# A change to a kernel

A Trainium2 kernel in raw Bass. Each change is traced through the code before it is run; then its result is given, and at the end why.

## The inputs

From the reference program:

~~~python
kernel_name = 'mk_lm_tower_d2_tok_ids512_r4_0eac89'
~~~

The reference program's inputs, by name, type and shape:

~~~text
x: int32 [8, 1024]
L0_tok_bin_embeddings: float32 [51, 128]
L0_tok_w1: float32 [1, 128]
L0_tok_b1: float32 [128]
L0_tok_w2: float32 [128, 128]
L0_tok_b2: float32 [128]
L0_attn_ln1_g: float32 [128]
L0_attn_ln1_b: float32 [128]
L0_attn_ln2_g: float32 [128]
L0_attn_ln2_b: float32 [128]
L0_attn_time_decay: float32 [128]
L0_attn_tm_q: float32 [1, 1, 128]
L0_attn_tm_k: float32 [1, 1, 128]
L0_attn_tm_v: float32 [1, 1, 128]
L0_attn_tm_g: float32 [1, 1, 128]
L0_attn_Wq: float32 [128, 128]
L0_attn_Wk: float32 [128, 128]
L0_attn_Wv: float32 [128, 128]
L0_attn_Wg: float32 [128, 128]
L0_attn_Wo: float32 [128, 128]
L0_attn_rms_scale: float32 [128]
L0_attn_W1: float32 [512, 128]
L0_attn_W2: float32 [128, 512]
L0_ffn_Wr: float32 [128, 8]
L0_ffn_W1: float32 [8, 128, 512]
L0_ffn_b1: float32 [8, 512]
L0_ffn_W2: float32 [8, 512, 128]
L0_ffn_b2: float32 [8, 128]
L1_attn_Lambda_re: float32 [128, 64]
L1_attn_Lambda_im: float32 [128, 64]
L1_attn_P: float32 [128, 64, 2]
L1_attn_B: float32 [128, 64, 2]
L1_attn_C: float32 [128, 64, 2]
L1_attn_D: float32 [128]
L1_attn_log_step: float32 [128]
L1_ffn_gate_w: float32 [4, 128]
L1_ffn_thr_w: float32 [1, 128]
L1_ffn_fc1_w: float32 [4, 128, 128]
L1_ffn_lora_A: float32 [4, 128, 16]
L1_ffn_lora_B: float32 [4, 16, 128]
L1_ffn_fc2_w: float32 [4, 128, 128]
~~~

## The kernel

This version passes the check below. Parts that the changes do not touch are left out, as marked.

~~~python
import numpy as np
import concourse.bass as bass
from concourse import mybir
from contextlib import ExitStack
F32 = mybir.dt.float32
I32 = mybir.dt.int32
U32 = mybir.dt.uint32
ALU = mybir.AluOpType
ACT = mybir.ActivationFunctionType
AX = mybir.AxisListType
P = 128
BATCH, SEQ, D = 8, 1024, 128
TILES = SEQ // P
NT = BATCH * TILES
TOK = BATCH * SEQ
HALF = 512
BINS = 51
class Steps:
    def __init__(self, eng, sem, i=0, per=0):
        self.eng, self.sem, self.base, self.per, self.n = eng, sem, i * per, per, 0
    def link(self, ins):
        ins.then_inc(self.sem, 1)
        self.n += 1
        self.eng.wait_ge(self.sem, self.base + self.n)
# ... lines 25 to 28 left out
    def __init__(self, nc, ctx, tag, banks=None):
        self.nc, self.ctx, self.tag, self.banks, self.used, self.sems = nc, ctx, tag, banks, 0, []
        ctx.callback(USED.extend, self.sems)
    def sb(self, name, shape, dt=F32):
        return self.ctx.enter_context(self.nc.sbuf_tensor(f"{self.tag}_{name}", shape, dt))
    def ps(self, shape=(P, HALF)):
        bank = self.banks[:, self.used, 0:int(np.prod(shape[1:]))]
# ... lines 36 to 39 left out
    def sem(self, name):
        self.sems.append(self.nc.alloc_semaphore(f"{self.tag}_{name}"))
        return self.sems[-1]
# ... lines 43 to 63 left out
def guess_root(nc, act, dst, var, s_out, s_act, n):
    nc.scalar.activation(dst[:, :], var[:, :], ACT.Ln).then_inc(s_act, 1)
    act.wait_ge(s_act, n + 1)
    nc.scalar.activation(dst[:, :], dst[:, :], ACT.Exp, scale=-0.5).then_inc(s_out, 1)
def refine_root(nc, st, r, var, tmp):
    TT = nc.vector.tensor_tensor
# ... lines 70 to 81 left out
def row_stats(nc, k, stats, mean, rstd, tag):
    with ExitStack() as ctx:
        m = Mem(nc, ctx, tag, k["banks"])
        var, sq = m.sb("var", [P, NT]), m.sb("sq", [P, NT])
        s_dve, s_var, s_guess, s_act = m.sem("dve"), m.sem("var"), m.sem("guess"), m.sem("act")
        with nc.Block() as block:
            @block.vector
            def _(dve):
                st = Steps(dve, s_dve)
                merge_stats(nc, st, stats[:, :, :], mean[:, :], sq[:, :], var[:, :]).then_inc(s_var, 1)
# ... lines 92 to 98 left out
def load_constants(nc, w, k):
    with ExitStack() as ctx:
        m = Mem(nc, ctx, "ld", k["banks"])
        s_in, s_ps, s_cp = m.sem("in"), m.sem("turned"), m.sem("copied")
# ... lines 103 to 119 left out
        with nc.Block() as block:
            @block.sync
            def _(sp):
                j = 0
                for src, n in loads:
                    sp.dma_start(raw[0:src.shape[0], j:j + n, :], src).then_inc(s_in, 16)
                    j += n
                sp.wait_ge(s_id, 4)
                sp.dma_start(k["bins"][0:BINS, 0:P], w["L0_tok_bin_embeddings"]).then_inc(s_in, 16)
                sp.dma_start(k["bins"][64:64 + BINS, P:2 * P], w["L0_tok_bin_embeddings"]).then_inc(s_in, 16)
                sp.wait_ge(s_in, 16 * (len(loads) + nvec + 2))
            @block.scalar
            def _(act):
                for j, n in enumerate(vectors):
                    nc.scalar.dma_start(raw[j:j + 1, len(jobs), :], w[n].rearrange("(a c) -> a c", a=1)).then_inc(s_in, 16)
                for j, n in enumerate(tms):
                    nc.scalar.dma_start(raw[len(vectors) + j:len(vectors) + j + 1, len(jobs), :],
                                        w[n].rearrange("a b c -> (a b) c")).then_inc(s_in, 16)
# ... lines 138 to 149 left out
            def _(pe):
                pe.wait_ge(s_id, 5)
                pe.wait_ge(s_in, 16 * (len(loads) + nvec + 2))
# ... lines 153 to 157 left out
            def _(dve):
                for j, (n, dst) in enumerate(every):
                    dve.wait_ge(s_ps, j + 1)
                    nc.vector.tensor_copy(dst, rows[j % 2][:, 0:n]).then_inc(s_cp, 1)
def embed_tokens(nc, w, k, H, stats):
    with ExitStack() as ctx:
# ... lines 164 to 181 left out
        inv = [m.sb(f"inv{u}", [P, 4]) for u in range(2)]
# ... lines 183 to 186 left out
        s_in, s_f, s_w, s_wc = m.sem("in"), m.sem("float"), m.sem("weights"), m.sem("wcopied")
# ... lines 188 to 190 left out
        s_dve, s_dve2 = m.sem("dve"), m.sem("dve2")
        NG = TOK // HALF
        with nc.Block() as block:
            @block.sync
            def _(sp):
                sp.dma_start(til_i[:, :], w["x"].rearrange("b (t c) -> (b t) c", c=P)).then_inc(s_in, 16)
                sp.dma_start(w1[:, :], w["L0_tok_w1"].rearrange("a c -> c a")).then_inc(s_in, 16)
                sp.dma_start(w2[:, :], w["L0_tok_w2"]).then_inc(s_in, 16)
                sp.dma_start(b2[:, :], w["L0_tok_b2"].rearrange("(c a) -> c a", a=1)).then_inc(s_in, 16)
                x = w["x"].rearrange("b (t c) -> (b t) c", t=1).rearrange("(a b) c -> a (b c)", a=1)
                for c in range(4):
                    part = slice(TOK // 4 * c, TOK // 4 * c + TOK // 4)
                    sp.dma_start(tok[:, part], x[:, part].broadcast_to([P, TOK // 4])).then_inc(s_tok[c], 16)
            @block.tensor
            def _(pe):
                pe.wait_ge(s_f, 1)
# ... lines 207 to 242 left out
            def _(act):
# ... lines 244 to 249 left out
                def keep_turned(g, u):
                    act.wait_ge(s_pT, g + 1)
                    nc.scalar.copy(pT[u][:, :], pp[u][:, 0:2 * P]).then_inc(s_pTc, 1)
                def keep(g, u):
                    act.wait_ge(s_emb, g + 1)
                    nc.scalar.copy(H[:, bass.ds(g * 4, 4), :], pe_[u][:, :].rearrange("p (s d) -> p s d", s=4)).then_inc(s_out, 1)
                act.wait_ge(s_in, 64)
# ... lines 257 to 273 left out
            def _(dve):
# ... lines 275 to 277 left out
                dve.wait_ge(s_in, 64)
                nc.vector.tensor_copy(til_f[:, :], til_i[:, :]).then_inc(s_f, 1)
# ... lines 280 to 287 left out
                def shift(g, u):
# ... lines 289 to 293 left out
                    nc.vector.tensor_tensor(ex[u][:, :, 1:BINS], ex[u][:, :, 1:BINS], spread(mx[u][:, :], BINS - 1),
                                            ALU.subtract).then_inc(s_sub, 1)
# ... lines 296 to 321 left out
    k["banks"] = m.ctx.enter_context(nc.psum_tensor("banks", [P, 8, HALF], F32))
# ... lines 323 to 333 left out
NL = len(LEVELS)
NEAR = LEVELS[-1]
UNIT = 2 * P
# ... lines 337 to 347 left out
def double_stats(nc, k, stats, mean, rstd, rstd2):
    with ExitStack() as ctx:
        m = Mem(nc, ctx, "dst", k["banks"])
        var, sq, var2 = (m.sb(n, [P, NT]) for n in ("var", "sq", "var2"))
        s_dve, s_var, s_out = m.sem("dve"), m.sem("var"), m.sem("guess")
        s_act = m.sem("act")
        TT, TS = nc.vector.tensor_tensor, nc.vector.tensor_scalar
# ... lines 355 to 379 left out
def attention(nc, w, k, H, X2, mean, rstd, stats):
    with ExitStack() as ctx:
# ... lines 382 to 400 left out
        kc, qc = m.sb("kc", [P, NL, SEQ // 2]), m.sb("qc", [P, NL, SEQ // 2])
# ... lines 402 to 412 left out
        PS = k["banks"]
# ... lines 414 to 423 left out
        with nc.Block() as block:
            @block.sync
            def _(sp):
                for dst, src in ((see, "c_see"), (heads, "c_heads"), (pick, "c_pick"), (up, "c_up"), (down, "c_down")):
                    sp.dma_start(dst[:, :], w[src]).then_inc(S["in"], 16)
                sp.wait_ge(S["in"], 80)
            @block.gpsimd
            def _(pool):
                TT = nc.gpsimd.tensor_tensor
                def mix(b, first):
                    pool.wait_ge(S["hs"], 2 * b + 2)
                    TT(diff, hs[:, 1:SEQ + 1], hs[:, 0:SEQ], ALU.subtract).then_inc(S["diff"], 1)
                    pool.wait_ge(S["ssv"], b + 1)
                    TT(root[:, :], ssv[:, :], half[:, :], ALU.pow).then_inc(S["root"], 1)
                def operands(b, first):
# ... lines 439 to 447 left out
                    ins.then_inc(S["kc"], 1)
# ... lines 449 to 458 left out
            def _(act):
# ... lines 460 to 476 left out
                def operands(b, first):
                    act.wait_ge(S["v"], b + 1)
                    nc.scalar.copy(flat(v), two_banks(2)).then_inc(S["vsb"], 1)
                    act.wait_ge(S["vT"], b + 1)
                    nc.scalar.copy(vT[:, :], two_banks(6)).then_inc(S["vTsb"], 1)
# ... lines 482 to 487 left out
                    for n, (name, b0, lo, hi) in enumerate((("vc01", 2, 0, 2), ("vc23", 6, 2, 4), ("vc4", 0, 4, 5))):
                        act.wait_ge(S[name], b + 1)
                        nc.scalar.copy(vc[:, lo:hi, :, :].rearrange("p a b c -> p (a b c)"), two_banks(b0, HALF * (hi - lo))).then_inc(S["vcsb"], 1)
                    act.wait_ge(S["kt"], b + 1)
                    nc.scalar.copy(flat(kendT), two_banks(2, P * (TILES - 1))).then_inc(S["ktsb"], 1)
# ... lines 493 to 504 left out
            def _(pe):
# ... lines 506 to 601 left out
                def values(k_):
                    g, (lo, hi) = k_ // 2, STEP[k_ % 2]
                    dst = PS[:, 4 + g // 2, UNIT * (g % 2):UNIT * (g % 2) + UNIT]
# ... lines 605 to 611 left out
                def core(b, first, last):
                    pe.wait_ge(S["kc"], b + 1)
# ... lines 614 to 656 left out
            def _(dve):
                TT, TS, STT = nc.vector.tensor_tensor, nc.vector.tensor_scalar, nc.vector.scalar_tensor_tensor
                def mix_part(st, b, k_):
                    if k_ == 0:
                        for t in range(TILES):
                            n = b * TILES + t
                            TS(X2[:, n, :], H[:, n, :], mean[:, bass.ds(n, 1)], rstd[:, bass.ds(n, 1)], ALU.subtract, ALU.mult)
                            ins = TS(xn[:, t, :], H[:, n, :], mean[:, bass.ds(n, 1)], rstd2[:, bass.ds(n, 1)], ALU.subtract, ALU.mult)
# ... lines 665 to 750 left out
                def add_out(b):
# ... lines 752 to 756 left out
                    for t in range(TILES):
                        nc.vector.bn_stats(stats[:, b * TILES + t, :], X2[:, b * TILES + t, :])
# ... lines 759 to 782 left out
def mlp(nc, w, k, H, X2, mean, rstd, stats, acc):
    with ExitStack() as ctx:
# ... lines 785 to 789 left out
        pf = [m.ps() for f in range(4)]
        po = [m.ps((P, 4, P)) for u in range(2)]
        s_xn, s_turned, s_h, s_up, s_gelu, s_down, s_out = (m.sem(n) for n in ("xn", "turned", "h", "up", "gelu", "down", "out"))
        s_dve = m.sem("dve")
        s_acc = [m.sem(f"acc{u}") for u in range(2)]
        reset_used(nc)
        G = NT // 4
        acc_v = acc.rearrange("(n p) c -> p n c", p=P)
        with nc.Block() as block:
            @block.sync
            def _(sp):
                for g, u, first, last, lead in pairs(sp, G):
                    sp.wait_ge(s_out, g + 1)
                    sp.dma_start(acc_v[:, bass.ds(g * 4, 4), :], H[:, bass.ds(g * 4, 4), :]).then_inc(s_acc[u], 16)
# ... lines 804 to 806 left out
            def _(dve):
                def normalise(g, u):
                    after(dve, s_turned, g - 1)
                    for t in range(4):
                        n = g * 4 + t
                        ins = nc.vector.tensor_scalar(xn[u][:, t, :], X2[:, n, :], mean[:, bass.ds(n, 1)], rstd[:, bass.ds(n, 1)],
                                                      ALU.subtract, ALU.mult)
                    ins.then_inc(s_xn, 1)
                def add(g, u):
                    st = Steps(dve, s_dve, g, 1)
                    c = bass.ds(g * 4, 4)
                    st.link(nc.vector.tensor_tensor(H[:, c, :], H[:, c, :], X2[:, c, :], ALU.add))
                    dve.wait_ge(s_down, g + 1)
                    nc.vector.tensor_tensor(H[:, c, :], H[:, c, :], po[u][:, :, :], ALU.add).then_inc(s_out, 1)
                    dve.wait_ge(s_out, g + 1)
                    for t in range(4):
                        nc.vector.bn_stats(stats[:, g * 4 + t, :], H[:, g * 4 + t, :])
                    st.close()
                normalise(0, 0)
                for g, u, first, last, lead in pairs(dve, G):
                    if not last:
                        normalise(g + 1, 1 - u)
# ... lines 829 to 832 left out
            def _(act):
# ... lines 834 to 837 left out
                for g, u, first, last, lead in pairs(act, G):
                    for f in range(4):
                        act.wait_ge(s_up, 4 * g + f + 1)
                        nc.scalar.activation(hid[u][:, f, :], pf[f][:, :], ACT.Gelu).then_inc(s_gelu, 1)
# ... lines 842 to 844 left out
            def _(pe):
# ... lines 846 to 851 left out
                def up(g, u):
                    pe.wait_ge(s_h, g + 1)
                    for f in range(4):
                        after(pe, s_gelu, 4 * g + f - 3)
                        nc.tensor.matmul(pf[f][:, :], k["W1T"][:, P * f:P * f + P], hT[u][:, :], start=True, stop=True).then_inc(s_up, 1)
# ... lines 857 to 879 left out
def moe_route(nc, w, k, H, mean, rstd, rows, lists, load_next):
    with ExitStack() as ctx:
        m = Mem(nc, ctx, "rt", k["banks"])
        Wr = m.sb("Wr", [P, EXPERTS])
        before, ids, iota = m.sb("before", [P, P]), m.sb("ids", [P, 2 * NT]), m.sb("iota", [P, P])
# ... lines 885 to 887 left out
        EN = lambda n, dt=F32: m.sb(n, [P, EXPERTS, NT], dt)
        lg, below, mask, eq, pref, tot = EN("lg"), EN("below"), EN("mask"), EN("eq"), EN("pref"), EN("tot")
        expo, prob = EN("expo"), m.sb("prob", [P, NT, EXPERTS])
        part, blk = EN("part"), EN("blk")
# ... lines 892 to 905 left out
        pa, pb, pc, pd = m.ps(), m.ps(), m.ps(), m.ps()
# ... lines 907 to 911 left out
        s_in, s_pe, s_dve, s_act, s_dve2, s_cnt, s_mask, s_dve3 = (m.sem(n) for n in (
            "in", "pe", "dve", "act", "dve2", "cnt", "mask", "dve3"))
# ... lines 914 to 918 left out
        with nc.Block() as block:
            @block.sync
            def _(sp):
                for dst, src in ((Wr, "L0_ffn_Wr"), (before, "c_before"), (ids, "c_ids"), (iota, "c_iota")):
                    sp.dma_start(dst[:, :], w[src]).then_inc(s_in, 16)
# ... lines 924 to 929 left out
                sp.wait_ge(s_in, 64)
            @block.vector
            def _(dve):
                def normalise(g, u):
                    after(dve, s_turned, g - 1)
                    after(dve, s_row[u], 8 * (g - u))
                    for t in range(4):
                        n = g * 4 + t
                        ins = nc.vector.tensor_scalar(xn[u][:, t, :], H[:, n, :], mean[:, bass.ds(n, 1)], rstd[:, bass.ds(n, 1)],
                                                      ALU.subtract, ALU.mult)
                    ins.then_inc(s_xn, 1)
                dve.wait_ge(s_in, 64)
# ... lines 942 to 944 left out
                normalise(0, 0)
                for g, u, first, last, lead in pairs(dve, G):
                    if not last:
                        normalise(g + 1, 1 - u)
# ... lines 949 to 951 left out
            def _(act):
                for g, u, first, last, lead in pairs(act, G):
                    act.wait_ge(s_turned, g + 1)
                    nc.scalar.copy(xT[u][:, :], pt[u][:, :]).then_inc(s_xT, 1)
# ... lines 956 to 974 left out
        with nc.Block() as block:
            @block.tensor
            def _(pe):
                pe.wait_ge(s_dve, 1)
                nc.tensor.transpose(pa[0:EXPERTS, 0:P], mx[:, :], k["ident"][:, :]).then_inc(s_pe, 1)
                pe.wait_ge(s_dve, 3)
                nc.tensor.matmul(pb[:, 0:EXPERTS], k["ones"][0:EXPERTS, :], dg[:, :], start=True, stop=True).then_inc(s_pe, 1)
                pe.wait_ge(s_dve, 5)
# ... lines 983 to 986 left out
                pe.wait_ge(s_dve2, 1)
                nc.tensor.matmul(pa[:, 0:EXPERTS], k["ones"][:, :], cnt[:, :], start=True, stop=True)
                nc.tensor.matmul(pc[:, :], before[:, :], flat(eq), start=True, stop=True)
                nc.tensor.matmul(pd[:, :], k["ones"][:, :], flat(eq), start=True, stop=True).then_inc(s_pe, 1)
                pe.wait_ge(s_dve2, 2)
# ... lines 992 to 994 left out
            def _(act):
                act.wait_ge(s_dve, 4)
                nc.scalar.activation(flat(expo), flat(below), ACT.Exp, scale=-1.0).then_inc(s_act, 1)
            @block.vector
            def _(dve):
                st = Steps(dve, s_dve)
# ... lines 1001 to 1007 left out
                st.link(nc.vector.tensor_tensor(below[:, :, :], spread(mx[:, :], NT), lg[:, :, :], ALU.subtract))
# ... lines 1009 to 1033 left out
                nc.vector.tensor_reduce(cnt[:, :], mask[:, :, :], AX.X, ALU.add).then_inc(s_dve2, 1)
                dve.wait_ge(s_pe, 4)
                nc.vector.tensor_scalar(need[:, :], pa[:, 0:EXPERTS], -1.0, float(CAP), ALU.mult, ALU.add)
                def ahead(within, whole):
# ... lines 1038 to 1041 left out
                    st.link(nc.vector.tensor_tensor(flat(pref), flat(pref), flat(tot), ALU.subtract))
                    st.link(nc.vector.tensor_tensor(flat(pref), flat(pref), within, ALU.add))
                ahead(pc[:, :], pd[:, :])
                st.link(nc.vector.tensor_tensor(pref[:, :, :], pref[:, :, :], spread(need[:, :], NT), ALU.is_lt))
                st.link(nc.vector.tensor_tensor(eq[:, :, :], eq[:, :, :], pref[:, :, :], ALU.mult))
                nc.vector.tensor_tensor(mask[:, :, :], mask[:, :, :], eq[:, :, :], ALU.add).then_inc(s_dve2, 1)
# ... lines 1048 to 1053 left out
                nc.vector.tensor_copy(flat(part), flat(parti))
                st.link(nc.vector.tensor_copy(flat(blk), flat(blki)))
            @block.sync
            def _(sp):
                sp.wait_ge(s_dve, 7)
                sp.dma_start(rows_v[:, :, P:ROW], prob[:, :, :]).then_inc(s_in, 16)
                sp.wait_ge(s_in, 80)
                sp.wait_ge(s_next, 16 * 13)
        with nc.Block() as block:
# ... lines 1063 to 1092 left out
            def _(act):
                for e, u, first, last, lead in pairs(act, EXPERTS):
                    for c in range(CH):
                        after(act, s_onep, CH * e + c - 1)
                        nc.scalar.copy(wide[c % 2][:, :, :], spread(part[:, e, bass.ds(8 * c, 8)], P)).then_inc(s_wide, 1)
# ... lines 1098 to 1107 left out
def moe_experts(nc, w, k, rows, acc, lists):
    with ExitStack() as ctx:
# ... lines 1110 to 1122 left out
        pf = [m.ps() for f in range(4)]
# ... lines 1124 to 1144 left out
        with nc.Block() as block:
# ... lines 1146 to 1156 left out
            def _(pool):
# ... lines 1158 to 1161 left out
                for e in range(-3, EXPERTS):
# ... lines 1163 to 1172 left out
                    for c in range(NBLK):
                        nc.gpsimd.indirect_dma_start(acc, bass.IndirectOffsetOnAxis(ap=lists[:, e, c:c + 1], axis=0), y[e % 2][:, c, :], None,
# ... lines 1175 to 1197 left out
            def _(act):
                def keep_turned(e, u):
                    for h in range(2):
                        act.wait_ge(s_turned, 2 * e + h + 1)
                        nc.scalar.copy(selT[h][:, :], pt[h][:, :]).then_inc(s_selT, 1)
                keep_turned(0, 0)
                for e, u, first, last, lead in pairs(act, EXPERTS):
                    act.wait_ge(s_wt, e + 1)
                    for h in range(2):
                        for f in range(4):
                            act.wait_ge(s_up, 8 * e + 4 * h + f + 1)
                            nc.scalar.activation(hid[h][:, f, :], pf[f][:, :], ACT.Gelu, bias=bs[u][:, f:f + 1]).then_inc(s_gelu, 1)
# ... lines 1210 to 1212 left out
            def _(pe):
# ... lines 1214 to 1220 left out
                def up(e, u):
                    pe.wait_ge(s_w[u], (e - u) * 24 + 48)
                    for h in range(2):
                        pe.wait_ge(s_selT, 2 * e + h + 1)
                        for f in range(4):
                            after(pe, s_gelu, 8 * e + 4 * h + f - 3)
                            nc.tensor.matmul(pf[f][:, :], W1[u][:, P * f:P * f + P], selT[h][:, :], start=True, stop=True).then_inc(s_up, 1)
# ... lines 1228 to 1244 left out
def ffn(nc, w, k, H, mean, rstd, out):
    with ExitStack() as ctx:
# ... lines 1247 to 1265 left out
        pf = [m.ps() for e in range(2)]
        po = [m.ps((P, 4, D)) for u in range(2)]
        s_in, s_t, s_tc, s_dve = m.sem("in"), m.sem("t"), m.sem("tc"), m.sem("dve")
        (s_xn, s_turned, s_xT, s_fc1, s_hid, s_low, s_lowc, s_gate, s_gatec, s_exp, s_weight, s_wide, s_wT, s_wl, s_o, s_y, s_dve2) = (m.sem(n) for n in (
            "xn", "turned", "xT", "fc1", "hid", "low", "lowc", "gate", "gatec", "exp", "weight", "wide", "wT", "wl", "o", "y", "dve2"))
# ... lines 1271 to 1273 left out
        with nc.Block() as block:
            @block.sync
            def _(sp):
                for e in range(FEXP):
                    sp.dma_start(raw[:, e, :], w["L1_ffn_fc2_w"][e]).then_inc(s_in, 16)
                sp.dma_start(raw[0:FEXP * LORA, 4, :], w["L1_ffn_lora_B"].rearrange("e r o -> (e r) o")).then_inc(s_in, 16)
                sp.dma_start(raw[0:FEXP, 5, :], w["L1_ffn_gate_w"]).then_inc(s_in, 16)
                sp.dma_start(raw[FEXP:FEXP + 1, 5, :], w["L1_ffn_thr_w"]).then_inc(s_in, 16)
                sp.dma_start(Ar[:, :, :], w["L1_ffn_lora_A"].rearrange("e h r -> h e r")).then_inc(s_in, 16)
                sp.wait_ge(s_in, 128)
            @block.tensor
            def _(pe):
                pe.wait_ge(s_in, 128)
# ... lines 1287 to 1296 left out
            def _(dve):
# ... lines 1298 to 1301 left out
                dve.wait_ge(s_in, 128)
# ... lines 1303 to 1308 left out
        with nc.Block() as block:
            @block.vector
            def _(dve):
                def normalise(g, u):
                    after(dve, s_turned, g - 1)
                    for t in range(4):
                        n = g * 4 + t
                        ins = nc.vector.tensor_scalar(xn[u][:, t, :], H[:, n, :], mean[:, bass.ds(n, 1)], rstd[:, bass.ds(n, 1)],
                                                      ALU.subtract, ALU.mult)
                    ins.then_inc(s_xn, 1)
                def logits(g, u):
                    st = Steps(dve, s_dve, g, 1)
                    dve.wait_ge(s_gate, g + 1)
                    st.link(nc.vector.tensor_reduce(t4[u][:, :], pg[:, :, 0:FEXP], AX.X, ALU.max))
                    nc.vector.tensor_tensor(lg[u][:, :, 0:FEXP], pg[:, :, 0:FEXP], spread(t4[u][:, :], FEXP), ALU.subtract)
                    nc.vector.tensor_copy(lg[u][:, :, FEXP:FEXP + 1], pg[:, :, FEXP:FEXP + 1]).then_inc(s_gatec, 1)
                    st.close()
                def weigh(g, u):
                    st = Steps(dve, s_dve2, g, 8)
# ... lines 1328 to 1334 left out
                    st.link(TT(e_, e_, spread(g_, FEXP), ALU.subtract))
# ... lines 1336 to 1345 left out
                def add(g, u):
                    dve.wait_ge(s_o, g + 1)
                    after(dve, s_store[u], 8 * (g - u))
                    nc.vector.tensor_tensor(yo[u][:, :, :], H[:, bass.ds(g * 4, 4), :], po[u][:, :, :], ALU.add).then_inc(s_y, 1)
                normalise(0, 0)
                for g, u, first, last, lead in pairs(dve, G):
                    if not first:
                        logits(g - 1, 1 - u)
                    if not last:
                        normalise(g + 1, 1 - u)
# ... lines 1356 to 1373 left out
            def _(act):
                def keep_turned(g, u):
                    act.wait_ge(s_turned, g + 1)
                    nc.scalar.copy(xT[u][:, :], pt[:, :]).then_inc(s_xT, 1)
                def relu(g, u, experts):
                    for e in experts:
                        act.wait_ge(s_fc1, FEXP * g + e + 1)
                        nc.scalar.activation(hid[u][:, e, :], pf[e % 2][:, :], ACT.Relu).then_inc(s_hid, 1)
# ... lines 1382 to 1386 left out
                def keep_low(g, u):
                    act.wait_ge(s_low, g + 1)
                    after(act, s_o, g - 1)
                    nc.scalar.copy(low[u][:, :], pl[:, :]).then_inc(s_lowc, 1)
# ... lines 1391 to 1403 left out
            def _(pe):
# ... lines 1405 to 1410 left out
                def hidden(g, u):
                    pe.wait_ge(s_xT, g + 1)
                    for e in range(FEXP):
                        after(pe, s_hid, FEXP * g + e - 1)
                        nc.tensor.matmul(pf[e % 2][:, :], k["fc1T"][:, e, :], xT[u][:, :], start=True, stop=True).then_inc(s_fc1, 1)
# ... lines 1416 to 1460 left out
NF = 8
COMPLEX = range(2, NF)
# ... lines 1463 to 1470 left out
def ssm_tables():
# ... lines 1472 to 1481 left out
    fwd, inv = [], []
    F = freqs()
    for c in range(NF):
        for wt_ in range(2):
# ... lines 1486 to 1493 left out
            fwd += mats
# ... lines 1495 to 1498 left out
            inv += [IC, IS] + ([-IS] if c in COMPLEX else [])
    f32 = lambda a: np.ascontiguousarray(a, dtype=np.float32)
    return {"c_tau2": f32(np.tile((tau.reshape(-1) ** 2), (P, 1))), "c_tau": f32(tau_cols), "c_halves": f32(halves),
            "c_kcos": f32((np.cos(ang) * wt).transpose(1, 0, 2)), "c_ksin": f32((-np.sin(ang) * wt).transpose(1, 0, 2)),
            "c_alt": f32(((-1.0) ** np.arange(P))[None] / SEQ),
            "c_fwd": f32(np.array(fwd).transpose(1, 0, 2)), "c_inv": f32(np.array(inv).transpose(1, 0, 2))}
def matrix_at():
    at, n = {}, 0
    for c in range(NF):
        for h in range(2):
# ... lines 1509 to 1514 stand in the diff
            "rs": m.sb("rs", [2, 64]), "Drow": m.sb("Drow", [1, P]),
            "tau2": m.sb("tau2", [P, HALF]), "tau": m.sb("tau", [P, 12]), "halves": m.sb("halves", [P, 4]), "alt": m.sb("alt", [1, P]),
            "kcos": m.sb("kcos", [P, LQ, SEQ // 2]), "ksin": m.sb("ksin", [P, LQ, SEQ // 2])}
def load_ssm_inputs(sp, w, b, sem):
# ... lines 1519 to 1522 left out
    sp.dma_start(b["rs"][:, :], w["L1_attn_log_step"].rearrange("(a p) -> a p", a=2)).then_inc(sem, 16)
    sp.dma_start(b["Drow"][:, :], w["L1_attn_D"].rearrange("(a p) -> a p", a=1)).then_inc(sem, 16)
    for n in ("tau2", "tau", "halves", "alt"):
# ... lines 1526 to 1532 stand in the diff
        NA = 9
        rsT, sb_ = m.sb("rsT", [64, 2]), m.sb("sbc", [64, 2, 64])
# ... lines 1535 to 1543 left out
        late = [m.sb(f"late{j}", [P, 4, HALF]) for j in range(3)]
        sqr, guess, R = ([t[:, u, :] for u in range(4)] for t in late)
        A, B = ([W2[:, 32 * j + 16 * u:32 * j + 16 * u + 16, :, :].rearrange("p n a s -> p (n a s)").rearrange("p (h s) -> p h s", s=8)
                 for u in range(2)] for j in range(2))
        KP = [late[u][:, :, :].rearrange("p (a b) (c d) -> p a b c d", a=2, c=4) for u in range(2)]
# ... lines 1549 to 1555 stand in the diff
        two = lambda n: [m.sem(f"{n}{u}") for u in range(2)]
        s_guess, s_R = [m.sem(f"guess{u}") for u in range(2)], [m.sem(f"R{u}") for u in range(4)]
        s_S, s_Sc, s_act2, s_dve5 = two("S"), two("Sc"), m.sem("act2"), m.sem("dve5")
        flat = lambda t: t[:, :, :].rearrange("p a b -> p (a b)")
# ... lines 1560 to 1573 stand in the diff
                pe.wait_ge(s_dve, 2)
                I64 = k["ident"][0:64, 0:64]
                nc.tensor.transpose(pa[:, 64:128], sb_[:, :, :].rearrange("p a b -> p (a b)"), I64)
# ... lines 1577 to 1582 left out
                pe.wait_ge(s_dve, PRODUCTS_READY)
# ... lines 1584 to 1596 left out
                for t in range(4):
                    c = slice(P * t, P * t + P)
                    for q in range(LQ):
                        dst = (pc, pd)[q // 2][:, c]
                        nc.tensor.matmul(dst, kcos[:, q, c], PQ[:, q, 0, :], start=(q % 2 == 0), stop=False, skip_group_check=True)
                        ins = nc.tensor.matmul(dst, ksin[:, q, c], PQ[:, q, 1, :], start=False, stop=(q == 3), skip_group_check=True)
                        if q == 1:
                            nc.tensor.matmul(dst, alt[:, :], p512[:, :], start=False, stop=True, skip_group_check=True)
                ins.then_inc(s_pe, 1)
            @block.scalar
            def _(act):
                act.wait_ge(s_dve, 1)
                nc.scalar.activation(rsT[:, :], rsT[:, :], ACT.Exp).then_inc(s_act, 1)
                nc.scalar.preload_act_table_set("natural_log_exp_and_others")
                act.wait_ge(s_dve, SQUARE_READY)
# ... lines 1612 to 1627 left out
            def _(dve):
                st = Steps(dve, s_dve)
# ... lines 1630 to 1644 left out
                TT(mr[:, :], t1[:, 0, 0, :], t1[:, 0, 1, :], ALU.subtract)
# ... lines 1646 to 1657 left out
                st.link(TT(ci, t1[:, :, 1, :], t2[:, :, 1, :], ALU.subtract))
                st.link(TT(WW[:, 2], WW[:, 2], over(ns), MUL))
                assert st.n == PRODUCTS_READY
                def times(out, x, yr, yi, conj):
                    TT(t1[:, :, :, :], WW[:, x], over(yr), MUL)
                    st.link(TT(t2[:, :, :, :], WW[:, x], over(yi), MUL))
                    TT(WW[:, out, :, 0, :], t1[:, :, 0, :], t2[:, :, 1, :], ALU.add if conj else ALU.subtract)
                    st.link(TT(WW[:, out, :, 1, :], t1[:, :, 1, :], t2[:, :, 0, :], ALU.subtract if conj else ALU.add))
# ... lines 1666 to 1678 left out
                def reciprocals(i):
                    s5 = Steps(dve, s_dve5, i, 2)
                    for v in range(2):
# ... lines 1682 to 1687 left out
                        for n in range(TILES_EACH // 2):
                            n = i * TILES_EACH + v * (TILES_EACH // 2) + n
                            nc.vector.bn_stats(stats[:, n, :], H[:, n, :])
# ... lines 1691 to 1712 left out
                for v in range(LQ // 2):
# ... lines 1714 to 1735 left out
                    TT(a0, a0, a1, ALU.subtract)
# ... lines 1737 to 1744 left out
                    st.link(TT(a6, a6, a7, ALU.subtract))
                    TT(a1, a1, a5, MUL)
                    st.link(TT(a6, a6, a5, MUL))
                    for u in range(2):
                        TT(a1[:, u], kr[4 * u], a1[:, u], ALU.subtract)
                    for u in range(2):
                        ins = TT(a6[:, u], ki[4 * u], a6[:, u], ALU.subtract)
                    st.link(ins)
                    TT(a0[:, :, 0], a1[:, :, 0], a1[:, :, 1], ALU.add)
                    st.link(TT(a0[:, :, 1], a6[:, :, 0], a6[:, :, 1], ALU.subtract))
# ... lines 1755 to 1757 left out
                        STT(out=out(0), in0=unpair(a0[:, u, 1, :]), scalar=NT_(q), in1=unpair(a0[:, u, 0, :]), op0=MUL, op1=ALU.add)
                        ins = STT(out=out(1), in0=unpair(a0[:, u, 0, :]), scalar=T(q), in1=unpair(a0[:, u, 1, :]), op0=MUL, op1=ALU.add)
                    if v < LQ // 2 - 1:
# ... lines 1761 to 1775 stand in the diff
        names = "s02 d02 s13 d13 f0 f4 r1 n1 r3 n3".split()
        Y = {n: m.sb(n, [P, 2 * W_]) for n in names}
        KA, KB = m.sb("KA", [P, NF, 2, P]), m.sb("KB", [P, NF, P])
        dc = m.sb("dc", [P, 1])
        T1 = [m.sb(f"T1{u}", [P, 2, NB, P]) for u in range(2)]
        T2 = [m.sb(f"T2{u}", [P, 2, NB, P]) for u in range(2)]
        YF = m.sb("YF", [P, NF, 2, W_])
        Z = [m.sb(f"Z{j}", [P, 2 * W_]) for j in range(8)]
        F = [m.sb(f"F{j}", [P, 2 * W_]) for j in range(6)]
# ... lines 1785 to 1791 stand in the diff
        inputs = {0: ("f0", None), 1: ("f4", None), 2: ("r1", "n1"), 3: ("r1", "n1"), 4: ("d02", "d13"), 5: ("d02", "d13"),
                  6: ("r3", "n3"), 7: ("r3", "n3")}
        results = [((0,), 0), ((1,), 0), ((2, 3), 0), ((2, 3), 1), ((4, 5), 0), ((4, 5), 1), ((6, 7), 0), ((6, 7), 1)]
        def split(x, nb, st):
            y = {n: Y[n][:, 0:2 * nb * P] for n in names}
# ... lines 1797 to 1806 left out
        def forward(c, dst, nb):
            a, b = inputs[c]
            terms = [(0, a), (1, b)] if b else [(0, a)]
            for part in range(2):
# ... lines 1811 to 1834 stand in the diff
                        if j >= 4:
                            pe.wait_ge(s_zc, 8 * i + j - 3)
                        elif not isinstance(i, int):
                            pe.wait_ge(s_zc, 8 * (i - 1) + j + 5)
                        for h in range(2):
                            n = 0
                            for c in cs_:
                                for src, mat in (((0, 0), (1, 1)), ((0, 2), (1, 0)))[kind]:
                                    ins = nc.tensor.matmul(pz[j % 4][:, W_ * h:W_ * h + W_], inv[:, at[c, h] + mat, :], YF[:, c, src, :],
# ... lines 1844 to 1846 left out
                def spectrum(i):
                    pe.wait_ge(s_y, i + 1)
                    for c in range(NF):
                        if c >= 4:
                            pe.wait_ge(s_used, NF * i + c - 3)
                        elif not isinstance(i, int):
                            pe.wait_ge(s_used, NF * (i - 1) + c + 5)
                        forward(c, lambda p_: pf[c % 4][:, W_ * p_:W_ * p_ + W_], NB).then_inc(s_tile, 1)
                spectrum(0)
                pe.wait_ge(s_inv, 16)
                for i in passes(pe, BATCH // NB - 1):
                    back(i)
                    spectrum(i + 1)
# ... lines 1860 to 1865 stand in the diff
                    for j in range(8):
                        act.wait_ge(s_z, 8 * i + j + 1)
                        nc.scalar.copy(Z[j][:, :], pz[j % 4][:, :]).then_inc(s_zc, 1)
            @block.gpsimd
            def _(pool):
                for i in passes(pool, BATCH // NB):
                    for c in range(NF):
                        pool.wait_ge(s_used, NF * i + c + 1)
                        u = c % 2
                        o = lambda p_: YF[:, c, p_, :].rearrange("p (b h) -> p b h", b=NB)
# ... lines 1876 to 1878 left out
            def _(dve):
                def inputs_of(i, again=True):
                    s2 = Steps(dve, s_dve2, i, 1)
                    if again:
                        normalise(i)
                    dve.wait_ge(s_xu, i + 1)
                    split(lambda j: xu[:, j].rearrange("p w b h -> p (w b h)"), NB, s2).then_inc(s_y, 1)
                    s2.close()
                def normalise(i):
                    for b in range(NB):
                        for t in range(TILES):
# ... lines 1890 to 1913 stand in the diff
                        dve.wait_ge(s_prod, NF * i + c - 1)
                    elif not isinstance(i, int):
                        dve.wait_ge(s_prod, NF * (i - 1) + c + 7)
                    u = c % 2
                    src = pf[c % 4][:, :].rearrange("p (c b h) -> p c b h", c=2, b=NB)
                    TT(T1[u][:, :, :, :], src, KA[:, c, :, :].unsqueeze(2).broadcast_to([P, 2, NB, P]), MUL)
                    TT(T2[u][:, :, :, :], src, KB[:, c, :].unsqueeze(1).unsqueeze(1).broadcast_to([P, 2, NB, P]), MUL).then_inc(s_used, 1)
                def outputs(i, part, s3):
                    z0, z4, r1, i1, r2, i2, r3, i3 = (z[:, :] for z in Z)
                    sA, dA, sr, dr, si, di = (F[n][:, :] for n in range(6))
                    if part == 0:
# ... lines 1925 to 1928 left out
                    if part == 1:
# ... lines 1930 to 1932 left out
                    if part == 2:
# ... lines 1934 to 1936 left out
                    if part == 3:
# ... lines 1938 to 1940 left out
                    if part == 4:
                        TT(z0, z0, sr, ADD)
                        TT(z4, z4, di, SUB)
                    if part == 5:
                        STT(out=r1, in0=r3, scalar=C8, in1=r1, op0=MUL, op1=ADD)
                        s3.link(STT(out=i1, in0=i3, scalar=-C8, in1=i1, op0=MUL, op1=ADD))
                    if part in (6, 7):
                        for j in (0, 1) if part == 6 else (2, 3):
                            y = (z0, r1, z4, i1)[j]
                            for b in range(NB):
                                dst = H[:, bass.ds((i * NB + b) * TILES + 2 * j, 2), :]
                                ins = TT(dst, dst, y.rearrange("p (w b h) -> p w b h", w=2, b=NB)[:, :, b, :], ADD)
                        if part == 7:
                            s3.link(ins)
# ... lines 1955 to 1961 stand in the diff
                    s3 = Steps(dve, s_dve3, i, 4)
                    inputs_of(i + 1)
                    for c in range(NF):
# ... lines 1965 to 1968 left out
                for c in range(NF):
# ... lines 1970 to 1972 left out
def tower(nc, w, out):
    USED.clear()
    rows = nc.dram_tensor("rows", (TOK, ROW), F32).ap()
    acc = nc.dram_tensor("acc", (TOK, D), F32).ap()
    with ExitStack() as ctx:
        m = Mem(nc, ctx, "all")
        k = constants(nc, m)
        H = m.sb("H", [P, NT, D])
        mean, rstd = m.sb("mean", [P, NT]), m.sb("rstd", [P, NT])
        stats = m.sb("stats", [P, NT, 6])
        load_constants(nc, w, k)
        embed_tokens(nc, w, k, H, stats)
        with ExitStack() as ctx2:
            X2 = Mem(nc, ctx2, "x2").sb("X2", [P, NT, D])
            attention(nc, w, k, H, X2, mean, rstd, stats)
            row_stats(nc, k, stats, mean, rstd, "st_mlp")
# ... lines 1989 to 2003 stand in the diff
    import numpy as _np
    import concourse.bacc as _bacc
    from concourse import mybir as _mybir
# ... lines 2007 to 2017 left out
~~~

## The check

Each version is built for the chip and then run in the instruction-level simulator with its race detector on. The run must end, and the outputs must be finite and agree with the reference within bounds. A version can fail by a data race, a semaphore race, a deadlock, NaN or inf, wrong values, a read of memory that it has not written, or a refusal by the build. The simulator fills memory that was never written with NaN and refuses most reads of bytes that still belong to an earlier tile.

## Change 1, to the kernel above

~~~diff
--- before.py
+++ after.py
@@ -1509,6 +1509,7 @@
             at[c, h] = n
             n += 3 if c in COMPLEX else 2
     return at, n
+EARLY = matrix_at()[0][4, 0]
 def ssm_inputs(m):
     return {"rl": m.sb("rl", [64, 2, P]),
             "r3": m.sb("r3", [64, 3, 2 * P]),
@@ -1526,7 +1527,7 @@
         sp.dma_start(b[n][:, :], w["c_" + n]).then_inc(sem, 16)
     for n in ("kcos", "ksin"):
         sp.dma_start(b[n][:, :, :], w["c_" + n]).then_inc(sem, 16)
-def ssm_kernel(nc, w, k, Kt, b, H, acc, stats):
+def ssm_kernel(nc, w, k, Kt, b, H, acc, stats, fwd_early):
     rl, r3, rs, Drow, tau2, tau, halves, alt, kcos, ksin = (b[n] for n in "rl r3 rs Drow tau2 tau halves alt kcos ksin".split())
     with ExitStack() as ctx:
         m = Mem(nc, ctx, "sk", k["banks"])
@@ -1549,7 +1550,7 @@
         tmp = ([late[2][:, j, :].rearrange("p (u a b) -> p u a b", u=2, a=2) for j in range(4)]
                + [WW[:, j].rearrange("p v c n -> p (v c n)").rearrange("p (u a b) -> p u a b", u=2, a=2) for j in range(4)])
         PQ = m.sb("PQ", [P, LQ, 2, P])
-        odd = m.sb("odd", [P, 4 * P])
+        odd = late[0][:, 0, :]
         pa, pb, pc, pd = m.ps(), m.ps(), m.ps(), m.ps()
         ps = [m.ps((P, LQ, 64)) for u in range(2)]
         s_pe, s_dve, s_act, s_k = m.sem("pe"), m.sem("dve"), m.sem("act"), m.sem("k")
@@ -1560,14 +1561,17 @@
         CHUNKS = 4
         per = NT // CHUNKS
         s_H = [m.sem(f"H{c}") for c in range(CHUNKS)]
+        s_early = m.sem("early")
         acc_v = acc.rearrange("(n p) c -> p n c", p=P)
         with nc.Block() as block:
             @block.sync
             def _(sp):
                 for c in range(CHUNKS):
                     sp.dma_start(H[:, per * c:per * c + per, :], acc_v[:, per * c:per * c + per, :]).then_inc(s_H[c], 16)
+                sp.dma_start(fwd_early[:, :, :], w["c_fwd"][:, 0:EARLY, :]).then_inc(s_early, 16)
                 for c in range(CHUNKS):
                     sp.wait_ge(s_H[c], 16)
+                sp.wait_ge(s_early, 16)
             @block.tensor
             def _(pe):
                 nc.tensor.transpose(pa[0:64, 0:2], rs[:, :], k["ident"][0:2, 0:2]).then_inc(s_pe, 1)
@@ -1761,15 +1765,16 @@
                         st.link(ins)
                 ins.then_inc(s_k, 1)
                 dve.wait_ge(s_pe, 4)
-                st.link(nc.vector.tensor_copy(odd[:, :], pd[:, :]))
-                TT(Kt[:, 0:4, :].rearrange("p a b -> p (a b)"), pc[:, :], odd[:, :], ALU.add)
-                st.link(TT(Kt[:, 4:8, :].rearrange("p a b -> p (a b)"), pc[:, :], odd[:, :], ALU.subtract))
+                st.link(nc.vector.tensor_copy(odd, pd[:, :]))
+                TT(Kt[:, 0:4, :].rearrange("p a b -> p (a b)"), pc[:, :], odd, ALU.add)
+                st.link(TT(Kt[:, 4:8, :].rearrange("p a b -> p (a b)"), pc[:, :], odd, ALU.subtract))
                 st.link(TT(Kt[0:1, 0, :], Kt[0:1, 0, :], Drow[:, :], ALU.add))
-def ssm_convolve(nc, w, k, H, mean, rstd, Kt, stats):
+def ssm_convolve(nc, w, k, H, mean, rstd, Kt, stats, fwd_early):
     with ExitStack() as ctx:
         m = Mem(nc, ctx, "sc", k["banks"])
         at, NM = matrix_at()
-        fwd, inv = m.sb("fwd", [P, NM, P]), m.sb("inv", [P, NM, P])
+        fwd_late, inv = m.sb("fwd_late", [P, NM - EARLY, P]), m.sb("inv", [P, NM, P])
+        fwd = lambda n: fwd_early[:, n, :] if n < EARLY else fwd_late[:, n - EARLY, :]
         NB = 2
         W_ = NB * P
         xu = m.sb("xu", [P, 4, 2, NB, P])
@@ -1785,7 +1790,7 @@
         pf = [m.ps() for j in range(4)]
         pz = [m.ps() for j in range(4)]
         s_inv, s_xu = m.sem("inv"), m.sem("xu")
-        s_in, s_f, s_kf, s_dve, s_dve2, s_kc = m.sem("in"), m.sem("f"), m.sem("kf"), m.sem("dve"), m.sem("dve2"), m.sem("kc")
+        s_in, s_f, s_kf, s_dve, s_dve2, s_ka = m.sem("in"), m.sem("f"), m.sem("kf"), m.sem("dve"), m.sem("dve2"), m.sem("ka")
         s_y, s_tile, s_used, s_z, s_zc, s_h, s_prod, s_dve3 = (m.sem(n) for n in ("y", "tile", "used", "z", "zc", "h", "prod", "dve3"))
         TT, MUL, ADD, SUB = nc.vector.tensor_tensor, ALU.mult, ALU.add, ALU.subtract
         STT = nc.vector.scalar_tensor_tensor
@@ -1811,24 +1816,26 @@
                 n = 0
                 for h in range(2):
                     for j, name in terms:
-                        ins = nc.tensor.matmul(dst(part), fwd[:, at[c, h] + part + j, :], Y[name][:, h * nb * P:(h + 1) * nb * P],
+                        ins = nc.tensor.matmul(dst(part), fwd(at[c, h] + part + j), Y[name][:, h * nb * P:(h + 1) * nb * P],
                                                start=(n == 0), stop=(n == 2 * len(terms) - 1), skip_group_check=True)
                         n += 1
             return ins
+        def spectrum_part(c, part):
+            return pz[c // 2][:, P * (2 * (c % 2) + part):P * (2 * (c % 2) + part) + P]
         with nc.Block() as block:
             @block.sync
             def _(sp):
-                sp.dma_start(fwd[:, :, :], w["c_fwd"]).then_inc(s_in, 16)
+                sp.dma_start(fwd_late[:, :, :], w["c_fwd"][:, EARLY:NM, :]).then_inc(s_in, 16)
                 sp.dma_start(inv[:, :, :], w["c_inv"]).then_inc(s_inv, 16)
                 sp.wait_ge(s_inv, 16)
             @block.tensor
             def _(pe):
-                pe.wait_ge(s_in, 16)
                 pe.wait_ge(s_kf, 1)
                 for c in range(NF):
-                    ins = forward(c, lambda p_: pf[c // 2][:, P * (2 * (c % 2) + p_):P * (2 * (c % 2) + p_) + P], 1)
+                    if c == 4:
+                        pe.wait_ge(s_in, 16)
+                    ins = forward(c, lambda p_: spectrum_part(c, p_), 1)
                 ins.then_inc(s_f, 1)
-                pe.wait_ge(s_kc, 1)
                 def back(i):
                     pe.wait_ge(s_prod, NF * i + NF)
                     for j, (cs_, kind) in enumerate(results):
@@ -1860,6 +1867,11 @@
                 back(BATCH // NB - 1)
             @block.scalar
             def _(act):
+                act.wait_ge(s_f, 1)
+                for c in range(NF):
+                    for j in range(2 if c else 1):
+                        ins = nc.scalar.copy(KA[:, c, j, :], spectrum_part(c, 0))
+                ins.then_inc(s_ka, 1)
                 for i in passes(act, BATCH // NB):
                     if not isinstance(i, int):
                         act.wait_ge(s_h, i)
@@ -1890,24 +1902,19 @@
                             n = (i * NB + b) * TILES + t
                             ins = nc.vector.tensor_scalar(xu[:, t // 2, t % 2, b, :], H[:, n, :], mean[:, bass.ds(n, 1)], rstd[:, bass.ds(n, 1)], SUB, MUL)
                     ins.then_inc(s_xu, 1)
-                normalise(0)
                 st = Steps(dve, s_dve)
                 st.link(nc.vector.memset(dc[:, :], 1.0))
                 st.link(nc.vector.memset(dc[0:1, :], 0.0))
                 split(lambda j: Kt[:, 2 * j:2 * j + 2, :].rearrange("p a b -> p (a b)"), 1, st).then_inc(s_kf, 1)
+                normalise(0)
                 dve.wait_ge(s_f, 1)
-                for c in range(NF):
-                    src = lambda p_: pf[c // 2][:, P * (2 * (c % 2) + p_):P * (2 * (c % 2) + p_) + P]
-                    nc.vector.tensor_copy(KA[:, c, 0, :], src(0))
-                    if c:
-                        nc.vector.tensor_copy(KA[:, c, 1, :], src(0))
-                        ins = nc.vector.tensor_copy(KB[:, c, :], src(1))
-                    else:
-                        ins = nc.vector.tensor_scalar(KB[:, c, :], src(1), dc[:, 0:1], None, MUL)
-                st.link(ins)
+                inputs_of(0, again=False)
+                nc.vector.tensor_scalar(KB[:, 0, :], spectrum_part(0, 1), dc[:, 0:1], None, MUL)
+                for c in range(1, NF):
+                    nc.vector.tensor_copy(KB[:, c, :], spectrum_part(c, 1))
+                dve.wait_ge(s_ka, 1)
                 st.link(nc.vector.tensor_scalar(KA[:, 0, 1, :], KA[:, 0, 0, :], dc[:, 0:1], None, MUL))
-                nc.vector.tensor_copy(KA[0:1, 0, 1, :], pf[0][0:1, P:2 * P]).then_inc(s_kc, 1)
-                dve.wait_ge(s_kc, 1)
+                st.link(nc.vector.tensor_copy(KA[0:1, 0, 1, :], spectrum_part(0, 1)[0:1, :]))
                 def products(i, c):
                     dve.wait_ge(s_tile, NF * i + c + 1)
                     if c >= 2:
@@ -1955,7 +1962,6 @@
                             for n in range(NB * TILES):
                                 ins = nc.vector.bn_stats(stats[:, i * (NB * TILES) + n, :], H[:, i * (NB * TILES) + n, :])
                             ins.then_inc(s_h, 1)
-                inputs_of(0, again=False)
                 for c in range(NF):
                     products(0, c)
                 for i in passes(dve, BATCH // NB - 1):
@@ -1989,15 +1995,16 @@
             mlp(nc, w, k, H, X2, mean, rstd, stats, acc)
         row_stats(nc, k, stats, mean, rstd, "st_moe")
         Kt = m.sb("Kt", [P, TILES, P])
+        fwd_early = m.sb("fwd_early", [P, EARLY, P])
         with ExitStack() as ctx2:
             ssm = ssm_inputs(Mem(nc, ctx2, "si"))
             with ExitStack() as ctx3:
                 lists = Mem(nc, ctx3, "moe").sb("lists", [P, EXPERTS, NBLK], U32)
                 moe_route(nc, w, k, H, mean, rstd, rows, lists, lambda sp, sem: load_ssm_inputs(sp, w, ssm, sem))
                 moe_experts(nc, w, k, rows, acc, lists)
-            ssm_kernel(nc, w, k, Kt, ssm, H, acc, stats)
+            ssm_kernel(nc, w, k, Kt, ssm, H, acc, stats, fwd_early)
         row_stats(nc, k, stats, mean, rstd, "st_ssm")
-        ssm_convolve(nc, w, k, H, mean, rstd, Kt, stats)
+        ssm_convolve(nc, w, k, H, mean, rstd, Kt, stats, fwd_early)
         row_stats(nc, k, stats, mean, rstd, "st_ffn")
         ffn(nc, w, k, H, mean, rstd, out)
 def kernel(**inputs):
~~~

### Trace

1. The hunks in order.
- `EARLY = matrix_at()[0][4, 0]` is a new constant.
- `ssm_kernel` gains the argument `fwd_early`, and `odd` becomes a view of `late[0]`.
- A new semaphore `s_early` and a DMA into `fwd_early` are added, with a wait on sync.
- `odd[:, :]` is rewritten as `odd`.
- `ssm_convolve` splits `fwd` into `fwd_early` and `fwd_late`; `s_kc` gives way to `s_ka`.
- `forward` calls `fwd(...)`. The kernel spectrum moves from `pf` to `pz` through `spectrum_part`.
- The sync load covers only `EARLY:NM`. PE waits on `s_in` at c == 4 and drops its wait on `s_kc`.
- ACT makes the `KA` copies. DVE reorders `normalise(0)` and `inputs_of(0)` and keeps `KB`.
- `tower` allocates `fwd_early` after `Kt`.

2. Indices of the split. `matrix_at` adds 2 for c = 0, 1 and 3 for c in 2..7, for each of two h. c = 0, 1 give 8 and c = 2, 3 give 12, so EARLY = 20; the total is NM = 8 + 36 = 44. For c = 3, h = 1 the base is 17 and `part + j` is at most 2, giving 19 < 20, an early index. For c = 4, h = 0 the index is 20, which maps to late index 0. The last is c = 7, h = 1, base 41, at most 43, late index 23 of 24. The bounds hold.

3. Who writes `fwd_early`? The sync queue loads `w["c_fwd"][:, 0:EARLY, :]` with +16 on `s_early`, and the same block ends with `sp.wait_ge(s_early, 16)`. The Trainium skill's DMA page says that only the full 16 means all data landed. The readers are in a later function, after that block and the blocks of `row_stats`. The tile is allocated beside `Kt` in the outer context, so no inner allocation takes its bytes. Late matrices are read from c == 4, after `pe.wait_ge(s_in, 16)`, and the single load on `s_in` reaches exactly 16.

4. `odd` over `late[0][:, 0, :]`. Its shape is [128, 512], equal to `pd`. Is anything in `late[0]` still live? It serves as `sqr`, then as `KP[0]`. The last printed DVE reads of the `kr`/`ki` operands are in the TTs before `st.link(ins)`. After that DVE works on a0 and PQ, increments `s_k` and waits for `s_pe` 4. PE cannot reach 4 before the PQ products exist. `tmp` uses `late[2]` and `WW`, not `late[0]`. The copy into `odd` is linked before both TTs read it. The exact `KP` writers are in left-out lines, but their data must precede the linked `kr`/`ki` reads. The alias closes.

5. Kernel spectrum in `pz`. c // 2 runs 0..3; columns are 128 * (2 * (c % 2) + part), at most 384..511, one bank. Each part is a complete accumulation group before the next opens, so a later `start` that clears bits harms no finished data. The last matmul increments `s_f`, and PE writes complete in order.

6. PE after the spectrum. `spectrum(0)` writes `pf[c % 4]`, which no longer holds the kernel spectrum, so the dropped `s_kc` wait is not needed there. It waits for `s_y` 1. Is `Y` overwritten while PE reads it for the kernel? DVE executes `dve.wait_ge(s_f, 1)` before `inputs_of(0, again=False)`, so those matmuls have finished. `split` for `Kt` increments `s_kf`, not `s_y`, hence no early pass.

7. When is `pz` overwritten? `back(0)` first does `pe.wait_ge(s_prod, NF * i + NF)`, value 8. Pool's work waits on `s_used`, which DVE increments in `products`, after `dve.wait_ge(s_ka, 1)` and after the linked copy of `spectrum_part(0, 1)[0:1, :]`. Thus ACT's reads (through `s_ka`) and DVE's reads (in queue order before a completed link) all precede the overwrite. ACT's own loop waits on `s_z` only after its copies.

8. `KA` and `KB`. ACT writes `KA[:, 0, 0]` and both halves for c = 1..7: 15 copies, the last one with `s_ka`. DVE writes `KA[:, 0, 1]` from `KA[:, 0, 0]` after `s_ka`, linked, then row 0 of it, linked. `KB[:, 0]` uses `dc`, whose memsets were linked. The `KB` copies have no link of their own, but two linked DVE instructions follow before `products(0, 0)`. All 16 `KA` blocks and 8 `KB` blocks have a writer. `spectrum_part(0, 1)` is columns 128..255 of `pz[0]`, the former `pf[0][0:1, P:2 * P]`.

9. Order for deadlock. DVE: `s_kf`, normalise, wait `s_f`, `s_y`, wait `s_ka`, products. PE: `s_kf`, `s_in`, `s_f`, `s_y`. ACT: `s_f`, `s_ka`. No cycle. `normalise(0)` raises `s_xu` to 1 before `inputs_of(0)` waits for it. `s_dve2` starts at pass 0 and the loop uses i + 1 as before. `inputs_of` is defined at the top of the DVE body. No use of `s_kc` is left in print.

10. Bank sharing. ACT reads `spectrum_part(c, 0)` and DVE reads `spectrum_part(c, 1)` from the same bank, and DVE waits on `s_ka` only afterwards. The skill's PSUM page calls even read against read by two engines a collision, and no semaphore excludes it here. Do they overlap in time? After `s_f`, ACT needs 15 copies of 128 columns, (172 + 128) / 1.2 = 250 ns each, about 3.8 µs. DVE first runs `split` on ten [128, 512] fp32 results, at roughly 0.6 µs each, near 6 µs, so its first `pz` read comes later. Both accesses are reads, so no bytes are in conflict. This leaves a hazard on silicon, though one whose detection here is doubtful.

11. Space. `fwd_early` adds 20 * 512 = 10240 bytes during the expert phase; `ssm_kernel` gets 2048 back from `odd`; the convolution is unchanged in sum. The totals of the expert phase are in left-out lines, so no sum can be formed.

12. Weighing. Values, semaphores and lifetimes trace cleanly. The riskiest new access is the shared reading of the `pz` banks by ACT and DVE; its overwrite is closed by `dve.wait_ge(s_ka, 1)` ahead of `products`, and the `split` before DVE's reads separates the two readers in time. A bank conflict is the first alternative and lack of space the second. The forecast is a pass.

Verdict before the run: it passes the check (chance of passing: 77 in 100).

### Result

The version failed with a data race.

~~~text
PsumBankConflict: PSUM bank conflict (core 0): DVE READ(banks) and the earlier Activation READ(banks) both use PSUM bank 4, partitions 0-31, and nothing orders them: the earlier instruction is Activation instruction #717 and engine DVE is only synchronized with Activation instructions through #714.
Prior Instruction I-8119 : ACT TensorCopy out=[dt.float32@sc_KA_set+384:[[2048, 128], [1, 128]]] in=[dt.float32@banks_set+2304:[[4096, 128], [1, 128]]] 
Current Instruction I-8311 : DVE TensorScalarPtr out=[dt.float32@sc_KB_set:[[1024, 128], [1, 128]]] in=[dt.float32@banks_set+2176:[[4096, 128], [1, 128]], dt.float32@sc_dc_set:[[1, 128], [1, 1]]] op0=AluOpType.mult reverse0=False op1=AluOpType.bypass reverse1=False apply_transpose=False is_tensor_scalar_addr=False is_scalar_tensor_tensor=False is_tensor_tensor_scan=False negate_second_output=False 
~~~

## Trying a fix

Step 10 found this sharing, then dismissed it by a time estimate. `banks_set+2304` is `spectrum_part(1, 0)` read by ACT, and `banks_set+2176` is `spectrum_part(0, 1)` read by DVE, both in bank 4. `dve.wait_ge(s_ka, 1)` must precede the first `KB` read, which also covers the other `pz` banks.

~~~diff
--- before.py
+++ after.py
@@ -1910,8 +1910,8 @@
                 dve.wait_ge(s_f, 1)
                 inputs_of(0, again=False)
+                dve.wait_ge(s_ka, 1)
                 nc.vector.tensor_scalar(KB[:, 0, :], spectrum_part(0, 1), dc[:, 0:1], None, MUL)
                 for c in range(1, NF):
                     nc.vector.tensor_copy(KB[:, c, :], spectrum_part(c, 1))
-                dve.wait_ge(s_ka, 1)
                 st.link(nc.vector.tensor_scalar(KA[:, 0, 1, :], KA[:, 0, 0, :], dc[:, 0:1], None, MUL))
                 st.link(nc.vector.tensor_copy(KA[0:1, 0, 1, :], spectrum_part(0, 1)[0:1, :]))
~~~

The last of the 15 ACT copies raises `s_ka`, so every DVE read of `pz` now follows every ACT read there. ACT needs only `s_f` for those copies, so no cycle arises, and no count or allocation changes. The later `pz` writes of PE still wait for `s_prod`, which depends on DVE after its reads. A second fault could still hide in the convolution's left-out lines or the reordered `Y` writes, but the traced waits cover these. Chance of passing: 90 in 100.

The patched version passed the check.

The pass confirms that the earlier `dve.wait_ge(s_ka, 1)` cures the fault: the spectrum reads of ACT and DVE are now ordered (the patched version was not run on a chip). It gives up the overlap of the `KA` copies with the `KB` reads. The forecast's "follows every ACT read there" is too wide: ACT reads `pz` again in `nc.scalar.copy(Z[j][:, :], pz[j % 4][:, :])`, after the `KB` reads. Its "the traced waits cover these" is too wide as well: the instruction that raises `s_prod` stands in left-out lines, so that part of the order of PE's later `pz` writes rests on the pass and not on printed code.

## Why change 1 failed

The Trainium skill's PSUM page decides this case: two different engines may not access one bank × 32-partition quadrant at the same time, read against read included. Before the change DVE alone read the spectrum, from `pf`, after `s_f`.

On a chip, the skill page says overlapping accesses raise `PSUM_COLLISION` and mostly corrupt the readers' data. Whether these two streams would overlap depends on timing and was not run.

The trace in hindsight. Step 10 said that no semaphore excludes the sharing, then relied on "near 6 µs" of `split` against "about 3.8 µs" of ACT copies and called detection "doubtful". Estimated durations are not an order, and the race detector asks for one. "Both accesses are reads, so no bytes are in conflict" is beside the point, because the rule the step had just cited goes by bank and quadrant.

Step 12 repeated the error with "separates the two readers in time". Its "semaphores and lifetimes trace cleanly" is false too, since step 10 had found two readers of one bank that no semaphore orders. It should have ranked this fault as certain for the checker. Its second alternative, lack of space, is not a fault: the failing version was built and ran as far as the conflict, and the patched version passed with the same allocations.

The counts in steps 2 and 8 hold: EARLY 20, 24 late matrices, 15 ACT copies.

To carry over. When a change splits the evacuation of PSUM between ACT and DVE, list the bank each engine reads between waits; a shared bank and quadrant needs an order between the two engines, such as a semaphore wait, or has to be avoided, for example with separate banks, even for two reads of disjoint columns, and estimated timing does not count as order.
